# A change to a kernel

A Trainium2 kernel in raw Bass. Each change is traced through the code before it is run; then its result is given, and at the end why.

## The inputs

From the reference program:

~~~python
kernel_name = 'mk_adj_preln_d4_adj_r2_2b8be6'
~~~

The reference program's inputs, by name, type and shape:

~~~text
x: float32 [4096, 128]
adj: float32 [4096, 4096]
L0_gnn_gat_W: float32 [3, 128, 128]
L0_gnn_gat_a: float32 [3, 256, 1]
L0_gnn_edge_Wih: float32 [384, 128]
L0_gnn_edge_Whh: float32 [384, 128]
L0_gnn_edge_bih: float32 [384]
L0_gnn_edge_bhh: float32 [384]
L0_gnn_node_Wih: float32 [384, 128]
L0_gnn_node_Whh: float32 [384, 128]
L0_gnn_node_bih: float32 [384]
L0_gnn_node_bhh: float32 [384]
L1_gnn_weight: float32 [128, 128]
L1_gnn_bias: float32 [128]
L2_gnn_W: float32 [128, 128]
L2_gnn_attn_src: float32 [1, 128]
L2_gnn_attn_dst: float32 [1, 128]
L3_gnn_evals: float32 [4096]
L3_gnn_t: float32 [1]
~~~

## The kernel

This version passes the check below. Parts that the changes do not touch are left out, as marked.

~~~python
from contextlib import ExitStack, nullcontext
import concourse.bass as bass
from concourse import mybir
F32 = mybir.dt.float32
BF16 = mybir.dt.bfloat16
I32 = mybir.dt.int32
ALU = mybir.AluOpType
ACT = mybir.ActivationFunctionType
AX = mybir.AxisListType
P = 128
N = 4096
C = 128
T = N // P
CH = 512
Q = N // CH
B = CH // P
G = T // B
SLOT = B * CH
# ... lines 19 to 24 stand in the diff
STEEP = 2.0 ** 126
NEAR_UNIT = 2.0 ** -64
TINY = 1e-15
MAXNORM = 1.0 - 1e-5
CLIP = 1.0 - 2.0 ** -23
# ... lines 30 to 33 left out
class Chain:
    def __init__(self, engine, sem):
        self.engine, self.sem, self.at, self.n = engine, sem, 0, 0
    def __call__(self, instruction):
        self.n += 1
        instruction.then_inc(self.sem, 1)
        self.engine.wait_ge(self.sem, self.at + self.n)
    def also(self, instruction):
        self.n += 1
        instruction.then_inc(self.sem, 1)
    def enter(self, i, per):
        self.kept, self.per = self.at + self.n, per
        self.at, self.n = i * per + self.kept, 0
    def leave(self, times):
        assert self.n == self.per, (self.n, self.per)
        self.at, self.n = self.kept + times * self.per, 0
class Count:
    def __init__(self):
        self.at, self.n = 0, 0
# ... lines 53 to 56 left out
        self.kept, self.per = self.at + self.n, per
        self.at, self.n = i * per + self.kept, 0
    def leave(self, times):
        assert self.n == self.per, (self.n, self.per)
        self.at, self.n = self.kept + times * self.per, 0
def s_flat(s, i):
# ... lines 63 to 70 stand in the diff
            return ctx.enter_context(nc.sbuf_tensor(name, shape, dt))
        def sem(name):
            return ctx.enter_context(nc.semaphore(name))
        banks = [ctx.enter_context(nc.psum_tensor(f"bank{i}", [P, CH], F32)) for i in range(8)]
        arena = sb("arena", [P, 189 * 256])
        def at(kb, *dims, dt=F32):
            n = 1
            for d in dims:
                n *= d
            words = n if dt == F32 else n // 2
            start = int(kb * 256)
            v = arena[:, start:start + words]
            if dt != F32:
                v = v.bitcast(dt)
            if len(dims) == 1:
                return v
            names = "abcd"[:len(dims)]
            return v.rearrange(f"p ({' '.join(names)}) -> p {' '.join(names)}", **dict(zip(names, dims)))
        ring = [at(8 * s, SLOT) for s in range(G)]
        ring_all = at(0, G * SLOT)
        groups = [r.rearrange("p (b i) -> p b i", b=B) for r in ring]
        X = at(64, T, C)
        R = 80
# ... lines 94 to 100 left out
        sums = at(R + 72, N)
# ... lines 102 to 108 left out
        e_bc = at(R + 32, 2 * HEADS, HALF)
        no_edge, not_positive_edge = (at(R + 80 + 4 * i, HALF, dt=BF16) for i in range(2))
        signed_e = at(R + 88, HALF)
        logits = [at(R + 16, HALF), at(R + 24, HALF), at(R + 96, HALF)]
# ... lines 113 to 117 left out
        supT, attT = at(R + 32, N), at(R + 48, N)
# ... lines 119 to 123 left out
        TMP = at(R + 48, T, C)
        ACC = at(R + 64, T, C)
        chunk = at(R + 80, CH)
        src_bc = at(R + 16, N)
        M2 = at(R, T, C)
        acc4, tmp4, h4 = (at(R + 48 + 2 * i, B, C) for i in range(3))
        hT4 = at(R + 54, CH)
# ... lines 131 to 139 stand in the diff
        wx = [sb(f"wih{i}", [P, 3 * C]) for i in range(2)]
        wh = [sb(f"whh{i}", [P, 3 * C]) for i in range(2)]
        ga = sb("ga", [P, 2 * HEADS])
        U = sb("U", [P, 2 * HEADS])
        bi = sb("bi", [P, 2, 3])
# ... lines 145 to 161 left out
        ones = sb("ones", [P, 1])
        sup_d = nc.dram_tensor("sup_d", (P, CH + N), F32, kind="Internal").ap()
        attT_d = nc.dram_tensor("attT_d", (P, CH + N), F32, kind="Internal").ap()
        hT_d = nc.dram_tensor("hT_d", (P, N), F32, kind="Internal").ap()
        e_d = nc.dram_tensor("e_d", (2 * HEADS, N), F32, kind="Internal").ap()
        nm_d = nc.dram_tensor("nm_d", (HEADS * T, P), F32, kind="Internal").ap()
        gat_d = nc.dram_tensor("gat_d", (3 * T, P), F32, kind="Internal").ap()
        names = """const_loaded edges_sloped src_second_broadcast hw_turned hw_turn_copied sums_copied
            support_group_ready first_dst_loaded first_loaded second_broadcast x_added gru_scaled ln_factors
            squares_ready dve_chain signed_chain plain_chain edges_scaled blocks_cleared edge_cols_copied
            ln_var ln_sd h_ready tiles_turned turn_copied u_ready v_ready v_copied v19_ready masks_ready
            support_copied support_stored edges_summed edges_ready edges_stored edge_cols_turned flag_ready
            e_broadcast logits_ready logits_used row_max_final den_scaled den_ready nm_turned nm_rows_ready
            nm_stored nm_used hw_ready hw_copied probs_ready probs_free heads_ready exponents_ready att_copied
# ... lines 176 to 187 stand in the diff
        freed = [sem(f"tile_freed{i}") for i in range(G)]
# ... lines 189 to 195 stand in the diff
        def settle(engine, name):
            engine.sem_inc(S[name], 1)
        block = ctx.enter_context(nc.Block())
        @block.sync
        def _(sp):
            def load(p, i, g, src):
                sp.wait_ge(freed[g], i + (used[p] + 1))
                dst = ring[g] if p == PASS_GATMAX else groups[g]
                sp.dma_start(dst, src).then_inc(loaded[g], 16)
            for k in range(4):
                sp.dma_start(X[:, G * k:G * k + G, :], x_v[:, G * k:G * k + G, :]).then_inc(x_loaded[k], 16)
            for dst, src in ((ident[:], ident_in), (gwT, gatWT), (ga[:], gata), (not_i[:], notI_in)):
# ... lines 208 to 214 stand in the diff
                        with sp.Fori(0, 4) as i:
                            for g in range(G):
                                n = used[p] + half * 8 + g // 4 + 1
                                for slot, dst, src in (
                                        (g % 4, ring[g % 4], natural[:, bass.ds(i * G + g, 1), half * HALF:(half + 1) * HALF]
                                         .rearrange("p r j -> p (r j)")),
                                        (4 + g % 4, groups[4 + g % 4], v[:, B * g:B * g + B, bass.ds(i * CH + half * 4 * CH, CH)])):
                                    sp.wait_ge(freed[slot], i * 2 + n)
                                    sp.dma_start(dst, src).then_inc(loaded[slot], 16)
                elif p == PASS_GATMAX:
                    for half in range(2):
                        with sp.Fori(0, 4) as i:
                            for g in range(G):
# ... lines 228 to 236 stand in the diff
        def _(pool):
            pool.memset(ones[:], 1.0).then_inc(S["ones_ready"], 1)
            for name, n in (("logits_used", 3), ("probs_free", 4)):
                for _ in range(n):
# ... lines 241 to 256 left out
            any_negative = pool.value_load(flag_i[NEG0:NEG0 + 1, 0:1], min_val=0, max_val=N)
            def broadcast(first_row, half, place, signal):
                for h in range(HEADS):
                    pool.dma_start(e_bc[:, place * HEADS + h, :],
                                   e_d[first_row + h, half * HALF:(half + 1) * HALF].partition_broadcast(P))\
                        .then_inc(S[signal], 16)
# ... lines 263 to 267 left out
            for half in range(2):
# ... lines 269 to 273 left out
                for part in (2 * half, 2 * half + 1):
                    with pool.Fori(0, 2) as i:
                        for g in range(G):
                            n = 16 * (used[PASS_MAX] + 4 * part + g // 4 + 1)
                            if part in (0, 3):
                                pool.wait_ge(loaded[g % 4], i * 32 + n)
# ... lines 280 to 282 left out
                            pool.wait_ge(loaded[4 + g % 4], i * 32 + n)
# ... lines 284 to 304 left out
            def weigh(q, g):
                k = HEADS * g + HEADS - 1
                pool.wait_ge(S["probs_ready"], q * (G * HEADS) + (k + 1))
                pool.wait_ge(S["diagonal_clear"], q * G + (g + 1))
                settle(pool, "pool_settled")
                pool.tensor_tensor(probs[k % 4], probs[k % 4], groups[g], ALU.mult).then_inc(S["last_head_ready"], 1)
            load_nm(0, 0)
            load_nm(1, 1)
            def weigh_pair(qq, more):
                for i in range(2):
                    q = qq * 2 + i
                    for g in range(G):
                        if g == 2:
                            with pool.If(qq) if i == 0 else nullcontext():
                                pool.wait_ge(S["att_copied"], q + 2)
                                settle(pool, "pool_settled")
                                pool.dma_start(attT_d[:, bass.ds(q * CH, CH)], att_c).then_inc(S["att_stored"], 16)
# ... lines 322 to 336 left out
            pool.dma_start(attT_d[:, Q * CH:], att_c).then_inc(S["att_stored"], 16)
            pool.wait_ge(S["support_stored"], 16 * Q)
            for i in range(Q // 2):
                pool.dma_start(supT[:, pieces[i]], sup_d[:, CH + 2 * i * CH:CH + 2 * (i + 1) * CH]).then_inc(cells_loaded[i], 16)
                if i == 0:
                    pool.wait_ge(S["att_stored"], 16 * Q)
# ... lines 343 to 351 left out
            for half, signal in enumerate(("src_broadcast", "src_second_broadcast")):
                pool.dma_start(src_bc[:, half * HALF:(half + 1) * HALF],
                               gat_d[half * (T // 2):(half + 1) * (T // 2), :].rearrange("t p -> (t p)").partition_broadcast(P))\
                    .then_inc(S[signal], 16)
            pool.wait_ge(S["gat_rows_ready"], 2)
# ... lines 357 to 378 stand in the diff
                pool.dma_start(out_v[:, bass.ds(q * B, B), :], X[:, bass.ds(q * B, B), :]).then_inc(S["out_stored"], 16)
            pool.wait_ge(S["out_stored"], 16 * Q)
        @block.tensor
        def _(pe):
# ... lines 383 to 385 left out
            def turn(l):
                for k in range(G):
# ... lines 388 to 390 left out
                    for b in range(B):
                        last = pe.transpose(banks[turned[0] % 2][:, b * P:(b + 1) * P], H[:, B * k + b, :], ident[:])
# ... lines 393 to 404 left out
            def product(p, u, stationary, grows=None):
                def product_chunk(q, grows):
                    for g in range(G):
                        pe.wait_ge(loaded[g], q * 16 + 16 * (used[p] + 1))
# ... lines 409 to 413 left out
                        last.then_inc(freed[g], 1)
# ... lines 415 to 419 left out
            def turn_chunk(q, u):
                pe.wait_ge(S["chunk_evacuated"], q + (8 * u + 1))
                for b in range(B):
                    last = pe.transpose(banks[1][:, b * P:(b + 1) * P], chunk[:, b * P:(b + 1) * P], ident[:])
                last.then_inc(S["chunk_turned"], 1)
# ... lines 425 to 440 left out
            with pe.Fori(0, Q) as q:
                for g in range(G):
                    pe.wait_ge(S["masks_ready"], q * (2 * G) + 2 * (g + 1))
                    for b in range(B):
                        t = B * g + b
                        first, end = t == 0, t == T - 1
# ... lines 447 to 449 left out
                    last.then_inc(freed[g], 1)
# ... lines 451 to 469 left out
            pe.sem_inc(S["support_copied"], 1)
            with pe.Fori(0, Q) as q:
                pe.wait_ge(S["support_copied"], q + 1)
                for g in range(G):
# ... lines 474 to 477 left out
                    last.then_inc(freed[4 + g % 4], 1)
            pe.wait_ge(S["den_ready"], 2)
            pe.transpose(banks[0][0:HEADS * T, 0:P], nmf[:, 2, :], ident[:]).then_inc(S["nm_turned"], 1)
# ... lines 481 to 499 left out
            for _ in range(2):
                pe.sem_inc(S["att_copied"], 1)
            with pe.Fori(0, Q // 2) as qq:
                for i in range(2):
                    q = qq * 2 + i
                    pe.wait_ge(S["att_copied"], q + 1)
                    for k in range(G * HEADS):
# ... lines 507 to 509 left out
                        else:
                            pe.wait_ge(S["last_head_ready"], q * G + (g + 1))
# ... lines 512 to 555 left out
            def hyperbolic(q, first):
                if not first:
                    pe.wait_ge(S["chunk_evacuated"], q)
                for g in range(G):
                    if first:
                        pe.wait_ge(S["tangent_ready"], g + 1)
                    elif g == 6:
                        turn_normalised(q - 1)
                    elif g == 7:
                        project_chunk(q - 1)
                    pe.wait_ge(loaded[g], q * 16 + 16 * (used[PASS_HYP] + 1))
                    for b in range(B):
                        last = pe.matmul(banks[0][:], M1[:, B * g + b, :], groups[g][:, b, :],
                                         start=(g == 0 and b == 0), stop=(g == G - 1 and b == B - 1))
                    last.then_inc(freed[g], 1)
                turn_chunk(q, 0)
            hyperbolic(0, True)
            with pe.Fori(1, Q) as q:
                hyperbolic(q, False)
            turn_normalised(Q - 1)
            project_chunk(Q - 1)
            pe.wait_ge(S["gat_cols_turned"], 1)
            pe.transpose(banks[2][0:T, 0:P], s[:, 9, :], ident[:]).then_inc(S["gat_cols_turned"], 1)
# ... lines 579 to 612 stand in the diff
        @block.scalar
        def _(act):
            def root(l, q):
                act.wait_ge(S["ln_var"], q + (G * l + 1))
                act.activation(ln[:, 1, :], ln[:, 0, :], ACT.Sqrt).then_inc(S["ln_sd"], 1)
            def turn_copy(l, k):
                act.wait_ge(S["tiles_turned"], G * l + k + 1)
                act.activation(HT[:, k * CH:(k + 1) * CH], banks[(G * l + k) % 2][:], ACT.Copy)\
                    .then_inc(S["turn_copied"], 1)
            def evacuate(q, p, u):
                act.wait_ge(freed[G - 1], q + (used[p] + 2))
                act.activation(chunk, banks[0][:], ACT.Copy).then_inc(S["chunk_evacuated"], 1)
                act.wait_ge(S["chunk_turned"], q + (8 * u + 1))
            for q in range(Q):
                root(0, q)
                if q == 0:
                    act.wait_ge(S["u_ready"], 1)
                    act.activation(U[:], banks[4][:, 0:6], ACT.Copy).then_inc(S["u_ready"], 1)
# ... lines 631 to 634 left out
            act.activation(V.rearrange("p t v -> p (t v)"), banks[5][:, 0:6 * T], ACT.Copy).then_inc(S["v_copied"], 1)
            act.wait_ge(S["sums_cleared"], 1)
            with act.Fori(0, Q) as q:
                act.wait_ge(freed[G - 1], q + 2)
                act.activation(sums[0:VC, bass.ds(q * CH, CH)], banks[3][0:VC, :], ACT.Copy).then_inc(S["sums_copied"], 1)
# ... lines 640 to 661 left out
            for part in range(4):
                with act.Fori(0, 2) as i:
                    for g in range(G):
                        if g % 2 == 0:
                            slot = (g + 1) % 4
                            act.wait_ge(loaded[slot], i * 32 + 16 * (used[PASS_MAX] + 4 * part + (g + 1) // 4 + 1))
# ... lines 668 to 670 left out
                            act.activation(not_positive_edge, ring[slot], ACT.Relu, bias=ones[:], scale=-STEEP)\
                                .then_inc(S["no_edge_ready"], 1)
# ... lines 673 to 678 left out
                        if g in (1, 6):
                            with act.If(i) if part == 0 else nullcontext():
                                if g == 1:
                                    act.wait_ge(freed[G - 1], i * 2 + (used[PASS_MAX] + 4 * part + 1))
                                    act.activation(sup_c, banks[2][:], ACT.Copy).then_inc(S["support_copied"], 1)
# ... lines 684 to 686 left out
            act.wait_ge(freed[G - 1], used[PASS_HEADS] + 1)
            act.activation(sup_c, banks[2][:], ACT.Copy).then_inc(S["support_copied"], 1)
            act.wait_ge(S["row_max_final"], 1)
            act.activation(s_flat(s, 0), s_flat(s, 0), ACT.Exp).then_inc(S["den_scaled"], 1)
            act.activation(s_flat(s, 1), s_flat(s, 1), ACT.Exp).then_inc(S["den_scaled"], 1)
# ... lines 692 to 694 left out
            act.activation(rows[:], banks[0][0:HEADS * T, 0:P], ACT.Copy).then_inc(S["nm_rows_ready"], 1)
            for t in range(T):
                act.wait_ge(S["hw_ready"], t + 1)
                act.activation(hW[:, t, :], banks[1 + t % 2][:, 0:HEADS * C], ACT.Copy).then_inc(S["hw_copied"], 1)
            with act.Fori(0, Q // 2) as qq:
                for i in range(2):
                    q = qq * 2 + i
                    for k in range(G * HEADS):
                        act.wait_ge(S["exponents_ready"], q * (G * HEADS * B) + B * (k + 1))
                        flat = probs[k % 4].rearrange("p b i -> p (b i)")
                        act.activation(flat, flat, ACT.Exp).then_inc(S["probs_ready"], 1)
# ... lines 706 to 710 left out
                        if k == 16:
                            with act.If(qq) if i == 0 else nullcontext():
                                act.wait_ge(S["att_stored"], q * 16)
                                settle(act, "act_settled")
            act.wait_ge(S["probs_free"], Q * G * HEADS + 4)
            act.activation(att_c, banks[1][:], ACT.Copy, scale=1.0 / HEADS).then_inc(S["att_copied"], 1)
            def scale_chunk(q):
# ... lines 718 to 720 left out
                for b in range(B):
                    last = act.activation(x_add[:, b * C:(b + 1) * C], banks[3][:, b * C:(b + 1) * C], ACT.Copy,
                                          scale=dg[:, B * q + b:B * q + b + 1])
# ... lines 724 to 740 left out
            for q in range(Q):
                for cell in range(2):
# ... lines 743 to 746 left out
                    act.activation(gr[cell], bank[0][:], ACT.Tanh, bias=bsum[:, cell, 0:1], scale=0.5).then_inc(S["gate_r"], 1)
                    act.activation(gz[cell], bank[1][:], ACT.Tanh, bias=bsum[:, cell, 1:2], scale=0.5).then_inc(S["gate_z"], 1)
# ... lines 749 to 753 left out
                    act.activation(gn[cell], gt[cell], ACT.Tanh, bias=bi[:, cell, 2:3]).then_inc(S["gate_n"], 1)
# ... lines 755 to 782 left out
            with act.Fori(0, Q) as q:
# ... lines 784 to 786 left out
                act.activation(acc4.rearrange("p b c -> p (b c)"), banks[1][:], ACT.Copy).then_inc(S["chunk_stored"], 1)
# ... lines 788 to 794 left out
                act.activation(hT4, banks[5][:], ACT.Copy).then_inc(S["turn_copied"], 1)
                act.wait_ge(S["mx_done"], q + (G + 1))
                act.activation(M2[:, bass.ds(q * B, B), :].rearrange("p b c -> p (b c)"), banks[6][:], ACT.Copy)\
# ... lines 798 to 801 left out
            act.activation(rows[0:T, :], banks[2][0:T, 0:P], ACT.Copy).then_inc(S["gat_rows_ready"], 1)
            for _ in range(2):
                act.sem_inc(S["signs_used"], 1)
            for half in range(2):
                with act.Fori(0, 4) as i:
                    for g in range(G):
                        act.wait_ge(loaded[g], i * 16 + 16 * (used[PASS_GATMAX] + 4 * half + 1))
                        act.wait_ge(S["signs_used"], i * G + (4 * G * half + g + 1))
                        settle(act, "act_settled")
                        act.activation(not_positive[g % 2], ring[g], ACT.Relu, bias=ones[:], scale=-STEEP)\
                            .then_inc(S["signs_ready"], 1)
                        act.wait_ge(S["signs_ready"], i * G + (4 * G * half + g + 1))
                        act.sem_inc(freed[g], 1)
            act.wait_ge(S["gat_cols_turned"], 3)
# ... lines 816 to 867 stand in the diff
                    flat = TMP[:, bass.ds(q * B, B), :].rearrange("p b c -> p (b c)")
                    act.activation(flat, flat, ACT.Exp).then_inc(S["exp_out"], 1)
            with act.Fori(0, Q // 2) as qq:
                for q in (qq * 2, qq * 2 + 1):
                    root(3, q)
                    act.wait_ge(S["ln_factors"], q + (Q + 1))
                    for b in range(B):
                        x_row, h_row = (a[:, bass.ds(q * B + b, 1), :].rearrange("p b c -> p (b c)") for a in (X, H))
                        last = act.activation(h_row, x_row, ACT.Relu, bias=ln[:, 2, b:b + 1], scale=ln[:, 1, b:b + 1])
# ... lines 877 to 879 left out
            act.activation(s[:, 7, :], s[:, 7, :], ACT.Exp).then_inc(S["exp_out"], 1)
            act.wait_ge(S["exp_out"], Q + 1)
            with act.Fori(0, Q) as q:
                evacuate(q, PASS_SPEC, 2)
                for b in range(B):
                    last = act.activation(M1[:, bass.ds(q * B + b, 1), :].rearrange("p b c -> p (b c)"),
                                          banks[1][:, b * C:(b + 1) * C], ACT.Copy,
                                          scale=s[:, 7, :][:, bass.ds(q * B + b, 1)])
                last.then_inc(S["chunk_stored"], 1)
            with act.Fori(0, Q) as q:
# ... lines 890 to 893 left out
        def _(dve):
# ... lines 895 to 942 left out
            v.memset(sums, 0.0).then_inc(S["sums_cleared"], 1)
# ... lines 944 to 957 left out
            with dve.Fori(0, Q) as q:
                ch.enter(q, G)
                for g in range(G):
                    dve.wait_ge(loaded[g], q * 16 + 16)
                    clear_diagonal(q, g, ch)
                    if g >= 2:
                        dve.wait_ge(freed[g - 2], q + 2)
                    else:
                        dve.wait_ge(freed[g + 6], q + 1)
                    v.tensor_scalar(mask_pos[g % 2], groups[g], 0.0, None, ALU.is_gt).then_inc(S["masks_ready"], 1)
# ... lines 968 to 971 left out
            dve.wait_ge(freed[G - 1], Q + 1)
# ... lines 973 to 1039 left out
            def maxima_part(part, link, signed):
                half, on_diagonal = part // 2, part in (0, 3)
                if part % 2 == 0 and signed:
                    dve.wait_ge(S["e_broadcast"], 16 * HEADS * (half + 1))
                    dve.wait_ge(S["second_broadcast"], 16 * HEADS * (half + 1))
                elif part % 2 == 0:
                    dve.wait_ge(S["second_broadcast" if half else "e_broadcast"], 16 * HEADS)
                with dve.Fori(0, 2) as i:
                    link.enter(i, (G + 2 * G * HEADS if signed else G // 2) + 1)
                    for g in range(G):
                        half_rows = ring[g % 4]
                        dve.wait_ge(loaded[g % 4], i * 32 + 16 * (used[PASS_MAX] + 4 * part + g // 4 + 1))
                        if on_diagonal:
                            dve.wait_ge(S["blocks_cleared"], i * G + (2 * G * half + g + 1))
                        if g % 2:
                            dve.wait_ge(S["no_edge_ready"], i * (G // 2) + (G * part + (g + 1) // 2))
# ... lines 1056 to 1073 left out
                        v.sem_inc(freed[g % 4], 1)
# ... lines 1075 to 1107 left out
            def exponents(q, qq, i, k, link, signed):
                g, h = k // HEADS, k % HEADS
                nm, buf = nm_c[i], probs[k % 4]
                if k == 0:
                    dve.wait_ge(nm_loaded[i], qq * (16 * HEADS) + 16 * HEADS)
                if h == 0:
                    dve.wait_ge(loaded[g], q * 16 + 16 * (used[PASS_HEADS] + 1))
                    clear_diagonal(q, g, link)
                    v.sem_inc(S["diagonal_clear"], 1)
# ... lines 1117 to 1127 left out
                if k == LAST - 1:
                    dve.wait_ge(S["exponents_ready"], q * (LAST * B) + LAST * B)
                    v.sem_inc(S["nm_used"], 1)
            def weigh(q, k):
                g, h = k // HEADS, k % HEADS
                if h < HEADS - 1:
                    dve.wait_ge(S["probs_ready"], q * LAST + (k + 1))
                    v.tensor_tensor(probs[k % 4], probs[k % 4], groups[g], ALU.mult).then_inc(S["heads_ready"], 1)
                elif g:
                    dve.wait_ge(S["heads_ready"], q * (G * (HEADS - 1)) + (HEADS - 1) * (g + 1))
                    dve.wait_ge(S["last_head_ready"], q * G + g)
                    v.sem_inc(freed[g - 1], 1)
            def free_last_group(q):
                dve.wait_ge(S["last_head_ready"], q * G + G)
                v.sem_inc(freed[G - 1], 1)
# ... lines 1143 to 1252 left out
            with dve.Fori(0, Q) as q:
# ... lines 1254 to 1256 left out
                dve.wait_ge(S["chunk_stored"], q + 1)
# ... lines 1258 to 1287 left out
            for half in range(2):
                if half:
                    dve.wait_ge(S["src_second_broadcast"], 16)
                with dve.Fori(0, 4) as i:
                    ch.enter(i, G + 1)
                    for g in range(G):
                        dve.wait_ge(S["signs_ready"], i * G + (4 * G * half + g + 1))
                        settle(dve, "dve_settled")
                        ch(v.tensor_tensor_reduce(masked_src, not_positive[g % 2], src_bc[:, half * HALF:(half + 1) * HALF],
                                                  FAR_UNIT, FAR, ALU.add, ALU.min, nmx[:, g:g + 1]))
                        v.sem_inc(S["signs_used"], 1)
                    ch(v.tensor_copy(s[:, 2 + half, :][:, bass.ds(i * G, G)], nmx[:, 0:G]))
# ... lines 1300 to 1304 left out
            ts(sc(3), dg[:], 0.0, None, ALU.is_gt)
            tt(sc(3), sc(3), ecol[:, :, 3], ALU.add)
            ts(sc(3), sc(3), float(N) - 0.5, -BIG, ALU.is_gt, ALU.mult)
            tt(sc(2), sc(2), sc(3), ALU.max)
            tt(sc(4), sc(1), sc(2), ALU.subtract)
# ... lines 1310 to 1352 stand in the diff
                    v.tensor_scalar(TMP[:, tiles, :], ACC[:, tiles, :], 0.0, None, ALU.min).then_inc(S["exp_in"], 1)
                    ch(v.scalar_tensor_tensor(X[:, tiles, :], ACC[:, tiles, :], 0.0, X[:, tiles, :], ALU.max, ALU.add))
            ch.leave(Q // 2)
            with dve.Fori(0, Q // 2) as qq:
                ch.enter(qq, 2 * LINKS_5)
                for q in (qq * 2, qq * 2 + 1):
                    tiles = bass.ds(q * B, B)
# ... lines 1360 to 1366 left out
            with dve.Fori(0, Q) as q:
                dve.wait_ge(S["chunk_turned"], q + (3 * Q + 1))
                settle(dve, "dve_settled")
                x4 = X[:, bass.ds(q * B, B), :]
# ... lines 1371 to 1412 left out
~~~

## The check

Each version is built for the chip and then run in the instruction-level simulator with its race detector on. The run must end, and the outputs must be finite and agree with the reference within bounds. A version can fail by a data race, a semaphore race, a deadlock, NaN or inf, wrong values, a read of memory that it has not written, or a refusal by the build. The simulator fills memory that was never written with NaN and refuses most reads of bytes that still belong to an earlier tile.

## Change 1, to the kernel above

~~~diff
--- before.py
+++ after.py
@@ -19,6 +19,7 @@
 HALF = N // 2
 HEADS = 3
 N_LOADS = 18
+STEPS = 2 * T
 FAR = 3e38
 BIG = 1e30
 FAR_UNIT = 2.0 ** 64
@@ -63,8 +64,8 @@
     return s[:, 3 * i:3 * i + 3, :].rearrange("p a t -> p (a t)")
 def build(nc, x, adj, adjT, diag, gatW, gatWT, gata, wih, whh, bih, bhh, w1, bias1, w2, att_s, att_d,
           evals, t_in, ident_in, notI_in, sel_in, out):
-    PASS_EDGES, PASS_MAX, PASS_HEADS, PASS_HYP, PASS_GATMAX, PASS_GAT, PASS_SPEC, PASS_BACK = range(8)
-    used = [8 * p + 8 * (p > PASS_MAX) for p in range(8)]
+    PASS_EDGES, PASS_MAX, PASS_HEADS, PASS_HYP, PASS_GATMAX, PASS_SPEC, PASS_BACK = range(7)
+    used = [8 * p + 8 * (p > PASS_MAX) for p in range(7)]
     ctx = ExitStack()
     with ctx:
         def sb(name, shape, dt=F32):
@@ -131,9 +132,9 @@
         not_positive = [at(R + 82 + 4 * i, HALF, dt=BF16) for i in range(2)]
         masked_src = at(R + 90, HALF)
         dst_all = [at(R + 48, N), at(R + 32, N)]
-        w_sum = at(R + 98, B, CH)
-        den_c = at(R + 106, CH)[0:1, :]
-        gat_p = [at(R + o, B, CH) for o in (16, 24, 82, 90)]
+        out_c = at(R + 98, HALF)
+        den_c = at(R + 106, CH)
+        gat_p = [at(R + o, HALF) for o in (16, 24, 82, 90)]
         ident = sb("ident", [P, P])
         not_i = sb("not_i", [P, 15 * P], BF16)
         sel = sb("sel", [P, 8])
@@ -176,12 +177,13 @@
             gates_done gate_r gate_z gate_n_in gate_n gru_out gru_turned mx_done mx_copied norms_ready
             norms_rooted tanh_in tanh_out log_in log_out tangent_ready chunk_evacuated chunk_turned
             chunk_stored acc_used gat_cols_turned gat_rows_ready gat_rows_stored src_broadcast gat_max_done
-            dst_loaded gat_slope_ready gat_logit_ready gat_exp_ready gat_w_ready gat_w_free signs_ready
+            dst_loaded den_cleared gat_slope_ready gat_logit_ready gat_exp_ready gat_w_ready gat_w_free signs_ready
             signs_used den_out den_turned exp_in exp_out ready_to_store out_stored ones_ready hT_stored
-            att_stored diagonal_clear last_head_ready gat_summed no_edge_ready den_summed sums_cleared
+            att_stored diagonal_clear last_head_ready no_edge_ready sums_cleared
             pool_settled pe_settled act_settled dve_settled""".split()
         S = {n: sem(n) for n in names}
         loaded = [sem(f"tile_loaded{i}") for i in range(G)]
+        gat_loaded = [sem(f"gat_loaded{i}") for i in range(G)]
         nm_loaded = [sem(f"nm_loaded{i}") for i in range(2)]
         cells_loaded = [sem(f"cells_loaded{i}") for i in range(Q // 2)]
         x_loaded = [sem(f"x_loaded{i}") for i in range(4)]
@@ -189,7 +191,7 @@
         x_v = x.rearrange("(t p) c -> p t c", p=P)
         out_v = out.rearrange("(t p) c -> p t c", p=P)
         natural = adj.rearrange("(r p) j -> p r j", p=P)
-        streams = {PASS_EDGES: adjT, PASS_HEADS: adjT, PASS_HYP: adjT, PASS_GAT: adjT, PASS_SPEC: adj, PASS_BACK: adjT}
+        streams = {PASS_EDGES: adjT, PASS_HEADS: adjT, PASS_HYP: adjT, PASS_SPEC: adj, PASS_BACK: adjT}
         def diagonal_blocks(slot):
             step = CH + P
             return arena[:, slot * SLOT:slot * SLOT + B * step].rearrange("p (b k) -> p b k", k=step)[:, :, 0:P]
@@ -208,7 +210,7 @@
                 sp.dma_start(dst, src).then_inc(S["first_loaded"], 16)
             for g in range(G):
                 sp.sem_inc(freed[g], 1)
-            for p in range(8):
+            for p in range(7):
                 if p == PASS_MAX:
                     v = adjT.rearrange("(t p) i -> p t i", p=P)
                     for half in range(2):
@@ -228,9 +230,21 @@
                                 load(p, i + 4 * half, g,
                                      natural[:, bass.ds(i * G + g, 1), half * HALF:(half + 1) * HALF]
                                      .rearrange("p r j -> p (r j)"))
+                    for n in range(STEPS):
+                        half, t, slot = n // T, n % T, n % G
+                        if n < G:
+                            sp.wait_ge(freed[slot], used[PASS_SPEC] + 1)
+                        else:
+                            sp.wait_ge(S["gat_w_ready"], n - G + 1)
+                        sp.dma_start(ring[slot], adjT[t * P:(t + 1) * P, half * HALF:(half + 1) * HALF])\
+                            .then_inc(gat_loaded[slot], 16)
                 else:
                     v = streams[p].rearrange("(t p) i -> p t i", p=P)
-                    with sp.Fori(0, Q) as q:
+                    if p == PASS_SPEC:
+                        for g in range(G):
+                            sp.wait_ge(S["gat_w_ready"], STEPS - G + g + 1)
+                            sp.dma_start(groups[g], v[:, B * g:B * g + B, 0:CH]).then_inc(loaded[g], 16)
+                    with sp.Fori(1 if p == PASS_SPEC else 0, Q) as q:
                         for g in range(G):
                             load(p, q, g, v[:, B * g:B * g + B, bass.ds(q * CH, CH)])
         @block.gpsimd
@@ -357,22 +371,10 @@
             pool.dma_start(gat_d[T:3 * T, :], rows[0:2 * T, :]).then_inc(S["gat_rows_stored"], 16)
             pool.wait_ge(S["gat_rows_stored"], 32)
             dst_v = gat_d[T:3 * T, :].rearrange("(h t) p -> h (t p)", h=2)
-            for piece, signal in ((slice(0, CH), "first_dst_loaded"), (slice(CH, N), "dst_loaded")):
+            for piece, signal in ((slice(0, HALF), "first_dst_loaded"), (slice(HALF, N), "dst_loaded")):
                 for h in range(2):
                     pool.dma_start(dst_all[h][:, piece], dst_v[h, piece].partition_broadcast(P)).then_inc(S[signal], 16)
-            def sum_weights(q, first):
-                for g in range(1, G):
-                    pool.wait_ge(S["gat_w_ready"], q * G + (g + 1))
-                    if g > 1:
-                        pool.wait_ge(S["gat_summed"], q * (G - 1) + (g - 1))
-                    elif not first:
-                        pool.wait_ge(S["den_summed"], q)
-                    settle(pool, "pool_settled")
-                    pool.tensor_tensor(w_sum, gat_p[0] if g == 1 else w_sum, gat_p[g % 4], ALU.add)\
-                        .then_inc(S["gat_summed"], 1)
-            sum_weights(0, True)
-            with pool.Fori(1, Q) as q:
-                sum_weights(q, False)
+            pool.memset(den_c, 0.0).then_inc(S["den_cleared"], 1)
             with pool.Fori(0, Q) as q:
                 pool.wait_ge(S["ready_to_store"], q + 1)
                 settle(pool, "pool_settled")
@@ -579,34 +581,44 @@
             pe.wait_ge(S["gat_max_done"], 1)
             pe.transpose(banks[2][0:2 * T, 0:P], s[:, 4:6, :].rearrange("p a t -> p (a t)"), ident[:])\
                 .then_inc(S["gat_cols_turned"], 1)
-            def attend(q, first):
-                if not first:
-                    pe.wait_ge(S["chunk_evacuated"], q + 8)
-                for g in range(G):
-                    pe.wait_ge(S["gat_w_ready"], q * G + (g + 1))
-                    if g == 3 and not first:
-                        finish(q - 1)
-                    for b in range(B):
-                        last = pe.matmul(banks[0][:], M2[:, B * g + b, :], gat_p[g % 4][:, b, :],
-                                         start=(g == 0 and b == 0), stop=(g == G - 1 and b == B - 1))
-                    last.then_inc(S["gat_w_free"], 1)
-                if not first:
-                    pe.wait_ge(S["den_out"], q)
-                pe.wait_ge(S["gat_summed"], q * (G - 1) + (G - 1))
-                for b in range(B):
-                    last = pe.matmul(banks[3][0:1, :], ones[:], w_sum[:, b, :], start=(b == 0), stop=(b == B - 1))
-                last.then_inc(S["den_summed"], 1)
-            def finish(q):
-                turn_chunk(q, 1)
-                pe.wait_ge(S["den_out"], q + 1)
-                settle(pe, "pe_settled")
-                for b in range(B):
-                    last = pe.transpose(banks[4][:, b:b + 1], den_c[0:1, b * P:(b + 1) * P], ident[0:1, 0:1])
+            out_banks = ((0, 1, 2, 3), (5, 6, 7, 0))
+            den_banks = (4, 1)
+            def turn_quarter(half, b):
+                q = B * half + b
+                pe.wait_ge(S["chunk_evacuated"], 8 + q + 1)
+                if q >= 2:
+                    pe.wait_ge(S["chunk_stored"], Q + q - 1)
+                for k in range(B):
+                    last = pe.transpose(banks[2 + b % 2][:, k * P:(k + 1) * P], out_c[:, b * CH + k * P:b * CH + (k + 1) * P], ident[:])
+                last.then_inc(S["chunk_turned"], 1)
+            def turn_denominators(half):
+                pe.wait_ge(S["den_out"], half + 1)
+                if half:
+                    pe.wait_ge(S["acc_used"], half)
+                for k in range(B):
+                    last = pe.transpose(banks[4][:, k * P:(k + 1) * P], den_c[:, k * P:(k + 1) * P], ident[:])
                 last.then_inc(S["den_turned"], 1)
-            attend(0, True)
-            with pe.Fori(1, Q) as q:
-                attend(q, False)
-            finish(Q - 1)
+            for n in range(STEPS):
+                half, t = n // T, n % T
+                buf, first, end = gat_p[n % 4], t == 0, t == T - 1
+                if 4 <= t < 8 and half:
+                    turn_quarter(0, t - 4)
+                if t == 8 and half:
+                    turn_denominators(0)
+                pe.wait_ge(S["gat_w_ready"], n + 1)
+                for b in range(B):
+                    if half and first and b == B - 1:
+                        pe.wait_ge(S["chunk_evacuated"], 8 + 1)
+                    pe.matmul(banks[out_banks[half][b]][:], M2[:, t, :], buf[:, b * CH:(b + 1) * CH], start=first, stop=end)
+                if half and first:
+                    pe.wait_ge(S["chunk_evacuated"], 8 + 2)
+                for b in range(B):
+                    last = pe.matmul(banks[den_banks[half]][32 * b:32 * b + 1, :], ones[:], buf[:, b * CH:(b + 1) * CH],
+                                     start=first, stop=end)
+                last.then_inc(S["gat_w_free"], 1)
+            for b in range(B):
+                turn_quarter(1, b)
+            turn_denominators(1)
             product(PASS_SPEC, 2, H, (S["h_ready"], 3 * G))
             pe.wait_ge(S["chunk_stored"], 3 * Q)
             product(PASS_BACK, 3, M1)
@@ -816,52 +828,57 @@
             act.wait_ge(S["gat_rows_stored"], 16)
             act.activation(rows[0:2 * T, :], banks[2][0:2 * T, 0:P], ACT.Copy).then_inc(S["gat_rows_ready"], 1)
             act.wait_ge(S["first_dst_loaded"], 32)
-            def slopes(q, g, first):
-                if g >= 4 or not first:
-                    act.wait_ge(S["gat_w_free"], q * G + (g - 3))
-                    act.wait_ge(S["gat_summed"], q * (G - 1) + (max(g - 4, 1) if g >= 4 else g - 3))
-                    settle(act, "act_settled")
-                for b in range(B):
-                    act.activation(gat_p[g % 4][:, b, :], dst_all[1][:, bass.ds(q * CH, CH)], ACT.Identity, scale=1.0,
-                                   bias=s[:, 8, B * g + b:B * g + b + 1]).then_inc(S["gat_slope_ready"], 1)
-            def copy_chunk(q):
-                act.wait_ge(S["gat_w_free"], q * G + G)
-                act.activation(chunk, banks[0][:], ACT.Copy).then_inc(S["chunk_evacuated"], 1)
-            def copy_denominators(q):
-                act.wait_ge(S["den_summed"], q + 1)
-                act.activation(den_c, banks[3][0:1, :], ACT.Copy).then_inc(S["den_out"], 1)
-            def store_chunk(q):
+            def slopes(n):
+                half, t = n // T, n % T
+                if n >= 4:
+                    act.wait_ge(S["gat_w_free"], n - 3)
+                if n == T:
+                    act.wait_ge(S["dst_loaded"], 32)
+                act.activation(gat_p[n % 4], dst_all[1][:, half * HALF:(half + 1) * HALF], ACT.Identity, scale=1.0,
+                               bias=s[:, 8, t:t + 1]).then_inc(S["gat_slope_ready"], 1)
+            def copy_out(half):
+                act.wait_ge(S["gat_w_free"], T * (half + 1))
+                if half:
+                    act.wait_ge(S["chunk_turned"], Q + B)
+                for b in range(B):
+                    act.activation(out_c[:, b * CH:(b + 1) * CH], banks[((0, 1, 2, 3), (5, 6, 7, 0))[half][b]][:], ACT.Copy)\
+                        .then_inc(S["chunk_evacuated"], 1)
+            def copy_denominators(half):
+                if half:
+                    act.wait_ge(S["den_turned"], half)
+                else:
+                    act.wait_ge(S["den_cleared"], 1)
+                for b in range(B):
+                    last = act.activation(den_c[32 * b:32 * b + 1, :], banks[(4, 1)[half]][32 * b:32 * b + 1, :], ACT.Copy)
+                last.then_inc(S["den_out"], 1)
+            def store_quarter(q):
                 act.wait_ge(S["chunk_turned"], q + (8 + 1))
-                act.activation(ACC[:, bass.ds(q * B, B), :].rearrange("p b c -> p (b c)"), banks[1][:], ACT.Copy)\
+                act.activation(ACC[:, q * B:q * B + B, :].rearrange("p b c -> p (b c)"), banks[2 + q % 2][:], ACT.Copy)\
                     .then_inc(S["chunk_stored"], 1)
-                act.wait_ge(S["den_turned"], q + 1)
-                act.activation(s[:, 6, :][:, bass.ds(q * B, B)], banks[4][:, 0:B], ACT.Copy).then_inc(S["acc_used"], 1)
-            def attention(q, first, more):
-                for g in range(G):
-                    if g < G - 1:
-                        slopes(q, g + 1, first)
-                    elif more:
-                        if first:
-                            act.wait_ge(S["dst_loaded"], 32)
-                        slopes(q + 1, 0, False)
-                    act.wait_ge(S["gat_logit_ready"], q * (G * B) + B * (g + 1))
-                    flat = gat_p[g % 4].rearrange("p b i -> p (b i)")
-                    act.activation(flat, flat, ACT.Exp).then_inc(S["gat_exp_ready"], 1)
-                    if not first:
-                        if g == 2:
-                            copy_chunk(q - 1)
-                        if g == 3:
-                            copy_denominators(q - 1)
-                        if g == 6:
-                            store_chunk(q - 1)
-            slopes(0, 0, True)
-            attention(0, True, True)
-            with act.Fori(1, Q - 1) as q:
-                attention(q, False, True)
-            attention(Q - 1, False, False)
-            copy_chunk(Q - 1)
-            copy_denominators(Q - 1)
-            store_chunk(Q - 1)
+            def store_denominators(half):
+                act.wait_ge(S["den_turned"], half + 1)
+                act.activation(s[:, 6, T // 2 * half:T // 2 * (half + 1)].rearrange("p (b k) -> p b k", b=B),
+                               banks[4][:].rearrange("p (k b z) -> p b k z", k=B, b=B)[:, :, :, 0], ACT.Copy).then_inc(S["acc_used"], 1)
+            slopes(0)
+            slopes(1)
+            for n in range(STEPS):
+                if n + 2 < STEPS:
+                    slopes(n + 2)
+                act.wait_ge(S["gat_logit_ready"], n + 1)
+                act.activation(gat_p[n % 4], gat_p[n % 4], ACT.Exp).then_inc(S["gat_exp_ready"], 1)
+                if n == T:
+                    copy_out(0)
+                if n == T + 1:
+                    copy_denominators(0)
+                if T + 6 <= n < T + 10:
+                    store_quarter(n - T - 6)
+                if n == T + 10:
+                    store_denominators(0)
+            copy_out(1)
+            copy_denominators(1)
+            for b in range(B):
+                store_quarter(B + b)
+            store_denominators(1)
             with act.Fori(0, Q // 2) as qq:
                 for q in (qq * 2, qq * 2 + 1):
                     act.wait_ge(S["exp_in"], q + 1)
@@ -1310,43 +1327,27 @@
             ts(sc(5), sc(1), SLOPE, None, ALU.mult)
             v.tensor_tensor(sc(5), sc(5), sc(2), ALU.subtract).then_inc(S["gat_max_done"], 1)
             dve.wait_ge(S["first_dst_loaded"], 32)
-            def scores(q, g):
-                buf = gat_p[g % 4]
-                for b in range(B):
-                    dve.wait_ge(S["gat_slope_ready"], q * (G * B) + (B * g + b + 1))
-                    v.scalar_tensor_tensor(buf[:, b, :], dst_all[0][:, bass.ds(q * CH, CH)], s[:, 0, B * g + b:B * g + b + 1],
-                                           buf[:, b, :], ALU.add, ALU.max).then_inc(S["gat_logit_ready"], 1)
-            def weights(q, g):
-                dve.wait_ge(loaded[g], q * 16 + 16 * (used[PASS_GAT] + 1))
-                dve.wait_ge(S["gat_exp_ready"], q * G + (g + 1))
-                settle(dve, "dve_settled")
-                v.scalar_tensor_tensor(gat_p[g % 4], groups[g], 0.0, gat_p[g % 4], ALU.is_gt, ALU.min)\
+            def scores(n):
+                half, t, buf = n // T, n % T, gat_p[n % 4]
+                if n == T:
+                    dve.wait_ge(S["dst_loaded"], 32)
+                dve.wait_ge(S["gat_slope_ready"], n + 1)
+                v.scalar_tensor_tensor(buf, dst_all[0][:, half * HALF:(half + 1) * HALF], s[:, 0, t:t + 1], buf,
+                                       ALU.add, ALU.max).then_inc(S["gat_logit_ready"], 1)
+            scores(0)
+            for n in range(STEPS):
+                if n + 1 < STEPS:
+                    scores(n + 1)
+                dve.wait_ge(gat_loaded[n % G], 16 * (n // G + 1))
+                dve.wait_ge(S["gat_exp_ready"], n + 1)
+                v.scalar_tensor_tensor(gat_p[n % 4], ring[n % G], 0.0, gat_p[n % 4], ALU.is_gt, ALU.min)\
                     .then_inc(S["gat_w_ready"], 1)
-                if g:
-                    dve.wait_ge(S["gat_w_ready"], q * G + g)
-                    v.sem_inc(freed[g - 1], 1)
-            def attention(q, more, first=False):
-                for g in range(G):
-                    if g < G - 1:
-                        scores(q, g + 1)
-                    elif more:
-                        if first:
-                            dve.wait_ge(S["dst_loaded"], 32)
-                        scores(q + 1, 0)
-                    weights(q, g)
-                dve.wait_ge(S["gat_w_ready"], q * G + G)
-                v.sem_inc(freed[G - 1], 1)
-            scores(0, 0)
-            attention(0, True, True)
-            with dve.Fori(1, Q - 1) as q:
-                attention(q, True)
-            attention(Q - 1, False)
             with dve.Fori(0, Q // 2) as qq:
                 ch.enter(qq, 8)
                 for q in (qq * 2, qq * 2 + 1):
                     tiles = bass.ds(q * B, B)
                     dve.wait_ge(S["chunk_stored"], q + (Q + 1))
-                    dve.wait_ge(S["acc_used"], q + 1)
+                    dve.wait_ge(S["acc_used"], 2)
                     ts(c4(6), sc(6)[:, tiles], 1e-8, None, ALU.add)
                     ch(v.reciprocal(c4(6), c4(6)))
                     tt(ACC[:, tiles, :], ACC[:, tiles, :], wide4(c4(6)), ALU.mult)
~~~

### Trace

1. Hunks in order.
 - `STEPS = 2 * T` = 64 is added.
 - PASS_GAT leaves the pass list, so `used` becomes [0, 8, 24, 32, 40, 48, 56].
 - `w_sum` is replaced by `out_c` (8 KiB at R+98); `den_c` grows to all partitions; `gat_p` is reshaped to [P, HALF].
 - Semaphores: `gat_summed` and `den_summed` go; `den_cleared` and eight `gat_loaded` come.
 - sync: 64 row-block loads into `ring`, then a special first trip of PASS_SPEC.
 - gpsimd: `dst_all` pieces become halves, `sum_weights` goes, and a `memset` of `den_c` comes.
 - tensor: unrolled 64 steps over banks 0-3 and 5-7,0, with denominators in banks 4 and 1.
 - scalar: `slopes`, `copy_out`, `copy_denominators`, `store_quarter`, `store_denominators`.
 - vector: unrolled scores and weights; `acc_used` is awaited at 2.

2. Space. R = 80. `out_c` covers 178 to 186 KiB and `den_c` 186 to 188, inside the 189 KiB arena. `gat_p` covers 96-104, 104-112, 162-170 and 170-178; `dst_all` covers 112-144, ACC 144-160, `chunk` 160-162, M2 80-96. No two overlap. `src_bc`, `not_positive` and `masked_src` share bytes with `gat_p`, but `slopes(0)` follows `act.wait_ge(S["first_dst_loaded"], 32)`, which follows the transposes of the finished maxima.

3. Slot counts. Do `freed` and `loaded` still agree without a GAT pass? Each `freed[g]` starts at 1 and GATMAX ends it at 49. Steps n < 8 wait `used[PASS_SPEC] + 1` = 49. Step 8 waits `gat_w_ready` 1, so weights(0) has read ring[0]; step 63 waits 56. DVE waits `16 * (n // G + 1)`: 16 at n=0, 80 at n=37, 128 at n=63. Each slot has one load in flight, so the DMA page's warning about two DMAs sharing a semaphore does not bite. In SPEC, slot g waits `gat_w_ready` 57+g, the weight step that last read it. Its load takes `loaded[g]` to 16*49, the value `product_chunk` wants at q=0. Trip q=1 waits `freed` 50, which PE gives. `evacuate` waits q+50. These agree.

4. Shapes and meaning. `adjT[t*P:(t+1)*P, half]` is [128, 2048], as is `ring[slot]`. Sources lie on partitions, so the bias `s[:, 8, t:t+1]`, the scalar `s[:, 0, t:t+1]` and the stationary M2[:, t, :] all name tile t. Quarter b of half h is chunk q = 4h+b, and `store_quarter` writes ACC tiles 4q to 4q+3.

5. The gat_p cycle. `slopes(4)` waits `gat_w_free` 1, i.e. PE finished step 0, which followed weights(0). Removing the pool wait is sound because pool no longer reads gat_p. ACT issues `slopes(n+2)` before exp(n): at n=2 it needs PE step 0, which needs exp(0) only. At n=40 `slopes(42)` needs 39 frees; at n=61 `slopes(63)` needs 60. DVE scores(n+1) needs slope n+2, already issued. No cycle. Both ACT and DVE wait `dst_loaded` at n=32 before the second half.

6. Denominator banks. Four accumulation groups are open in bank 4 at partitions 0, 32, 64, 96. Does one `start` clear another's bits? The Trainium skill's PSUM page makes the zero region bank times written quadrants, and each [1, 512] output lies in its own quadrant. Its TensorE page lists 0/32/64/96 as legal positions, and all use the same full row tile, so the row-tile collision does not apply. Each main output owns a bank.

7. The change of halves at n=32. Matmuls for b=0..2 go to banks 5, 6, 7. Bank 0 waits `chunk_evacuated` 9 (first copy done) and bank 1 waits 10 (second done). ACT issues `copy_out(0)` after exp(32), and `gat_w_free` 32 comes from step 31. PE's `gat_w_ready` 33 needs exp(32), not the copies, so there is no circle.

8. Banks 2 and 3 at n=36. `turn_quarter(0, 0)` writes bank 2 after waiting only `chunk_evacuated` 9, while bank 2 is read by copy b=2 (count 11). Is that a race? PE has just passed `gat_w_ready` 36 for step 35. That needs `gat_exp_ready` 36, from an ACT instruction behind all four copies. The PSUM page gives ScalarE as strict FIFO, and the kernel's own `last.then_inc` in `scale_chunk` rests on a later ACT completion covering earlier ones. So the copies are ordered, though indirectly. Bank 3 at n=37 follows likewise.

9. Later quarters. q=2 waits `chunk_stored` 9, and ACT's store_quarter(0) runs at n=38. Before it, slopes(40) needs 37 frees (PE at n=38 has given 38) and exp(38) needs scores(38), which DVE does before weights(37). No deadlock. q=3 waits 10: ACT at n=39 needs 38 frees, present. q=4 waits 11, freeing bank 2 of q=2; q=7 waits 14.

10. Denominators through `den_c`. Who writes the other 124 rows before the full transpose? `pool.memset(den_c, 0.0)`, and ACT waits `den_cleared` before its row copies; `den_out` then orders PE. Transposed column k*128+32b+0 holds quarter b, tile k. The `(k b z)` view with z=0 stored as `(b k)` gives tile 4b+k, at offset 16*half. `copy_denominators(1)` waits `den_turned` 1; the second transpose into bank 4 waits `acc_used` 1. Both single-partition ACT writes and reads start on quadrants.

11. Tail. `copy_out(1)` waits `gat_w_free` 64 and `chunk_turned` 12, so `out_c` is free. PE reaches SPEC after `chunk_evacuated` 16 and `den_out` 2, so banks 0 and 1 are copied. Eight increments each of evacuated, turned and stored keep the offsets 2*8 and 3*8. DVE reads sc(6) after `acc_used` 2. TMP overwrites dst_all[0], whose only readers, DVE's scores, fed the awaited weights.

12. Bank entry at n=0. Bank 2 was copied to `rows` before the DMA that first_dst_loaded follows. Bank 1's last hyperbolic read set `chunk_stored` 8, awaited by DVE ahead of the normalised turn PE waited on. Earlier readers of banks 5-7 are ACT instructions older than exp(0) and DVE instructions older than weights(0); some of their waits are left out.

13. Removed `settle` calls only incremented counters that no printed line awaits; the replaced code has straight unrolled waits on literal values.

14. Weighing: no fault is established. The riskiest new access is the transpose into bank 2 at n=36, closed by `pe.wait_ge(S["gat_w_ready"], n + 1)` of the previous step, via ACT's in-order queue. The next risk is the matmul output at partition 96, which the TensorE page allows. The forecast is a pass.

Verdict before the run: it passes the check (chance of passing: 80 in 100).

### Result

The version passed the check. It also gave the right result on a Trainium2 chip.

## Why change 1 passed

A near version failed with a data race:

~~~text
PsumBankConflict: PSUM bank conflict (core 0): PE WRITE(bank4) and the earlier PE WRITE(bank4) both use PSUM bank 4, partitions 0-31, and nothing orders them: the earlier instruction is PE instruction #2634 and engine PE is only synchronized with PE instructions through #2606. PSUM collision: two Tensor Engine matmuls from different row tiles (stationary operands at SBUF partitions 0 and 32, tiling mode 32x128) write the same PSUM bank quadrant (partitions 0-127 and 0-127) without ordering. The PE array runs different row tiles of one tiling mode concurrently; on trn2 this is NRT error 1004 (PSUM_COLLISION) at 4 or more fp32 columns per matmul and silently wrong sums at 1-2 columns.
[cut]
~~~

From that version to this one (the hunks that bear on the fault; one other is left out):

~~~diff
--- before.py
+++ after.py
@@ -375,4 +375,5 @@
                 for h in range(2):
                     pool.dma_start(dst_all[h][:, piece], dst_v[h, piece].partition_broadcast(P)).then_inc(S[signal], 16)
+            pool.memset(den_c, 0.0).then_inc(S["den_cleared"], 1)
             with pool.Fori(0, Q) as q:
                 pool.wait_ge(S["ready_to_store"], q + 1)
@@ -595,8 +596,6 @@
                 if half:
                     pe.wait_ge(S["acc_used"], half)
-                for b in range(B):
-                    for k in range(B):
-                        last = pe.transpose(banks[4][:, B * b + k:B * b + k + 1], den_c[32 * b:32 * b + 1, k * P:(k + 1) * P],
-                                            ident[32 * b:32 * b + 1, 32 * b:32 * b + 1])
+                for k in range(B):
+                    last = pe.transpose(banks[4][:, k * P:(k + 1) * P], den_c[:, k * P:(k + 1) * P], ident[:])
                 last.then_inc(S["den_turned"], 1)
             for n in range(STEPS):
@@ -848,4 +847,6 @@
                 if half:
                     act.wait_ge(S["den_turned"], half)
+                else:
+                    act.wait_ge(S["den_cleared"], 1)
                 for b in range(B):
                     last = act.activation(den_c[32 * b:32 * b + 1, :], banks[(4, 1)[half]][32 * b:32 * b + 1, :], ACT.Copy)
@@ -857,5 +858,6 @@
             def store_denominators(half):
                 act.wait_ge(S["den_turned"], half + 1)
-                act.activation(s[:, 6, T // 2 * half:T // 2 * (half + 1)], banks[4][:, 0:T // 2], ACT.Copy).then_inc(S["acc_used"], 1)
+                act.activation(s[:, 6, T // 2 * half:T // 2 * (half + 1)].rearrange("p (b k) -> p b k", b=B),
+                               banks[4][:].rearrange("p (k b z) -> p b k z", k=B, b=B)[:, :, :, 0], ACT.Copy).then_inc(S["acc_used"], 1)
             slopes(0)
             slopes(1)
~~~

The easiest place to break was `turn_denominators`: the four denominator rows lie at partitions 0, 32, 64 and 96, and all must be turned into bank 4.

The near version transposed each row alone, `den_c[32 * b:32 * b + 1, k * P:(k + 1) * P]`. Its operands therefore started at four different partitions, which are four row tiles, and every output went to partitions 0-127 of bank 4. The message names row tiles at SBUF partitions 0 and 32 with nothing ordering them; the pair is likely the b=0 and b=1 transposes. The PSUM page and the message give the same rule: different row tiles of one tiling mode may not write one bank quadrant at the same time, and software must order them.

Here `pe.transpose(banks[4][:, k * P:(k + 1) * P], den_c[:, k * P:(k + 1) * P], ident[:])` uses all 128 partitions, so its four writes share one row tile. That operand takes in 124 more rows. `pool.memset(den_c, 0.0)` gives them finite values, and `act.wait_ge(S["den_cleared"], 1)` puts the row copies after it. `store_denominators` then picks columns 128k + 32b through `[:, :, :, 0]`.

The denominator matmuls that fill banks 4 and 1 use `ones[:]` over all partitions, so they also share one row tile.

The trace in hindsight. The forecast was right. Step 6 named the row-tile collision but tested it only on the denominator matmuls. Step 10 took the "full transpose" through its clearing, its waits and its column map without saying that the full height is what avoids the collision; that gap is the near version's fault. Step 14 ranked the transpose into bank 2 at n=36 as the riskiest access; its chain through `gat_exp_ready` 36 holds. Step 12 rested partly on left-out waits for banks 5-7. The simulator result settles that doubt and the outputs at partition 96 for the check, and the chip run gave the right result as well.

To carry over. When rows kept at partitions 0, 32, 64 and 96 are transposed into one PSUM bank, check whether each transpose takes a different row tile. If a full-height transpose replaces them, check that every added row is written before it and that the read-out picks the right columns.
